# A change to a kernel

A Trainium2 kernel in raw Bass. Each change is traced through the code before it is run; then its result is given, and at the end why.

## The inputs

The reference program's inputs, by name, type and shape:

~~~text
x: float32 [3125, 256]
src: int32 [50000]
dst: int32 [50000]
edge_weight: float32 [50000]
L0_gnn_eps: float32 [1]
L0_gnn_w1: float32 [256, 256]
L0_gnn_b1: float32 [256]
L0_gnn_w2: float32 [256, 256]
L0_gnn_b2: float32 [256]
L1_gnn_W: float32 [4, 256, 64]
L1_gnn_att: float32 [4, 128]
L2_gnn_W1: float32 [256, 256]
L2_gnn_att_src1: float32 [4, 64]
L2_gnn_att_dst1: float32 [4, 64]
L2_gnn_b1: float32 [256]
L2_gnn_W2: float32 [256, 64]
L2_gnn_att_src2: float32 [1, 64]
L2_gnn_att_dst2: float32 [1, 64]
L2_gnn_b2: float32 [64]
L2_gnn_Wf: float32 [64, 256]
L2_gnn_bf: float32 [256]
L3_gnn_wq: float32 [256, 256]
L3_gnn_bq: float32 [256]
L3_gnn_wk: float32 [256, 256]
L3_gnn_bk: float32 [256]
L3_gnn_wv: float32 [256, 256]
L3_gnn_bv: float32 [256]
L3_gnn_ws: float32 [256, 256]
L3_gnn_bs: float32 [256]
L3_gnn_we: float32 [1, 1]
L3_gnn_be: float32 [1]
L3_gnn_g1: float32 [256]
L3_gnn_b1: float32 [256]
L3_gnn_g2: float32 [256]
L3_gnn_b2: float32 [256]
L3_gnn_w_ff1: float32 [256, 512]
L3_gnn_b_ff1: float32 [512]
L3_gnn_w_ff2: float32 [512, 256]
L3_gnn_b_ff2: float32 [256]
~~~

## The kernel

This version passes the check below. Parts that the changes do not touch are left out, as marked.

~~~python
from contextlib import ExitStack
import numpy as np
import concourse.bass as bass
from concourse import mybir
F32 = mybir.dt.float32
I32 = mybir.dt.int32
U8 = mybir.dt.uint8
ALU = mybir.AluOpType
ACT = mybir.ActivationFunctionType
AX = mybir.AxisListType.X
DVE_ENGINE = (mybir.EngineType.DVE,)
PE_ENGINE = (mybir.EngineType.PE,)
P = 128
N, E, D = 3125, 50000, 256
KC = D // P
BLOCKS = -(-N // P)
# ... lines 17 to 19 left out
G = 4
EP = -(-TILES // G)
# ... lines 22 to 24 left out
STEPS = EP * G + BLOCKS - 1
SPARTS = STEPS // G
U = 16
ITERS = STEPS // U
HALF = U // 2
V = 5
VITERS = BLOCKS // V
HEADS, HID = 4, 64
FF = 2 * D
# ... lines 34 to 37 left out
ACCW = D + 2 * HEADS + 1
# ... lines 39 to 41 left out
        self.sem, self.base, total = sem, {}, 0
        for stage, n in totals.items():
            self.base[stage], total = total, total + n
    def at(self, stage, n):
        return self.base[stage] + n
def due(n):
    return not isinstance(n, int) or n > 0
# ... lines 49 to 53 left out
def flow(eng, iters, width, hops, peeled=1):
    blocks = iters * width
    def body(it):
        for v in range(width):
            for lag, work in hops:
                b = width * it + v - lag
                if not isinstance(b, int) or 0 <= b < blocks:
                    work(b, (v - lag) % width, it + (v - lag) // width)
    for it in range(peeled):
# ... lines 63 to 69 stand in the diff
    return isinstance(it, int) and it == 0
def build(nc, x, src, dst, edge_weight, L0_gnn_eps, L0_gnn_w1, L0_gnn_b1, L0_gnn_w2, L0_gnn_b2,
          L1_gnn_W, L1_gnn_att, L2_gnn_W1, L2_gnn_att_src1, L2_gnn_att_dst1, L2_gnn_b1, L2_gnn_W2,
# ... lines 73 to 77 left out
    with ctx:
# ... lines 79 to 88 left out
        ACC = sb("ACC", [P, BLOCKS, ACCW])
        Y = sb("Y", [P, BLOCKS, D])
# ... lines 91 to 94 left out
        nodeA = sb("nodeA", [P, BLOCKS, HEADS])
        nodeB = sb("nodeB", [P, BLOCKS, HEADS])
        nodeC = sb("nodeC", [P, BLOCKS, HEADS])
        rows = sb("rows", [P, U, D + 1])
# ... lines 99 to 104 left out
        LG = sb("LG", [P, STEPS, HEADS])
# ... lines 106 to 110 left out
        LT, FT, BT = (rowbuf[0:SPARTS, i, :].rearrange("p (h j) -> p h j", h=HEADS) for i in range(3))
# ... lines 112 to 122 left out
        inT = flat[:, 0:V * D].rearrange("p (v k n) -> p v k n", v=V, k=KC)
        hidT = flat[:, V * D:V * (D + FF)].rearrange("p (v m n) -> p v m n", v=V, m=FF // P)
        ZW = D + 2 * HEADS
        keys = flat[:, V * (D + FF):V * (2 * D + FF)].rearrange("p (v c) -> p v c", v=V)
        assert V * (2 * D + FF) <= 3 * HEADS * ROW
        midT = {"L0": hidT[:, :, KC:2 * KC, :], "L2b": hidT[:, :, KC:2 * KC, :],
                "L3": keys.rearrange("p v (k n) -> p v k n", k=KC)}
        values = hidT[:, :, 0:KC, :].rearrange("p v m n -> p v (m n)")
# ... lines 131 to 150 left out
        at = [0]
# ... lines 152 to 175 left out
        stat = sb("stat", [P, 3 * V, 6])
        moments = sb("moments", [P, 3 * V, 2])
# ... lines 178 to 192 left out
        w1, w2 = sb("w1", [P, KC, D]), sb("w2", [P, KC, D])
        wz1, wz2 = sb("wz1", [P, KC, ZW]), sb("wz2", [P, KC, ZW])
        wz3 = sb("wz3", [P, KC, HID + 2])
        wf = sb("wf", [HID, D])
        wq, wk = sb("wq", [P, KC, D]), sb("wk", [P, KC, D])
        wv, ws = sb("wv", [P, KC, D]), sb("ws", [P, KC, D])
        wff1, wff2 = sb("wff1", [P, KC, FF]), sb("wff2", [P, FF // P, D])
# ... lines 200 to 202 left out
        bias = {}
# ... lines 204 to 209 left out
        b1c = sb("b1c", [P, KC])
        bff1c = sb("bff1c", [P, FF // P])
        scal = sb("scal", [P, 3])
        PS = [ctx.enter_context(nc.psum_tensor(f"PS{i}", [P, 512], F32)) for i in range(8)]
# ... lines 214 to 235 left out
        WIDTH = {"L0": D, "L1": D, "L2a": D, "L2b": HID, "L3": D + 1}
        EXTRAS = {"L1": HEADS, "L2a": 2 * HEADS + 1, "L2b": 3}
# ... lines 238 to 245 left out
        INPUT, MIDDLE, TERM = 0, V, 2 * V
# ... lines 247 to 254 left out
        def at_block(buf, b):
            return buf[:, bass.ds(b, 1), :].rearrange("p o c -> p (o c)")
        def by_head(table, heads):
            return table[:, 0:BLOCKS * heads].rearrange("p (b h) -> p b h", h=heads)
        def load_blocks(eng, it):
            k = U * it
            _, values = nc.values_load_multi_w_load_instructions(
# ... lines 262 to 264 left out
        def signal(name, totals):
            return Signal(ctx.enter_context(nc.semaphore(name)), totals)
        def each_of(stages, n):
            return {s: n for s in stages}
# ... lines 269 to 274 left out
        DEEP = ["L0", "L2b", "L3"]
        NORMS = {"L0": ("mlp",), "L1": ("gat",), "L2b": ("self",), "L3": ("attended", "fed", "last")}
        NORM_PLACE = {n: V * i for names in NORMS.values() for i, n in enumerate(names)}
# ... lines 278 to 281 left out
        consts_made = signal("consts_made", {"setup": 7})
        setup_v = signal("setup_v", {"setup": 0})
# ... lines 284 to 289 stand in the diff
        onehot_made = signal("onehot_made", each_of(SUMMING, STEPS))
        row_scaled = signal("row_scaled", each_of(SCALED, STEPS))
        extras_put = signal("extras_put", each_of(SCALED, STEPS))
        step_summed = signal("step_summed", each_of(SUMMING, STEPS))
        sum_added = signal("sum_added", each_of(SUMMING, STEPS))
        spread_landed = [signal(f"spread_landed{i}", each_of(SOFTMAX, 16 * ITERS)) for i in range(4)]
        lowhot_made = signal("lowhot_made", each_of(GAT, CHUNKS))
# ... lines 297 to 301 left out
        parts_made = signal("parts_made", each_of(GAT, PARTS_AT))
        query_spread = signal("query_spread", {"L3": STEPS})
        logit_made = signal("logit_made", each_of(GAT, CHUNKS) | {"L3": STEPS})
        edges_stored = signal("edges_stored", {"setup": 16})
        softmax_v = signal("softmax_v", {s: MAXIMA_AT.get(s, SHIFTED_AT[s]) for s in SOFTMAX})
        softmax_p = signal("softmax_p", {s: 5 + len(back_columns(s)) for s in SOFTMAX})
        softmax_a = signal("softmax_a", {s: 2 + len(back_columns(s)) for s in SOFTMAX})
# ... lines 309 to 315 stand in the diff
        branch_made = signal("branch_made", each_of(DEEP, BLOCKS))
        middle_ready = signal("middle_ready", each_of(DEEP, BLOCKS))
        mid_turned = signal("mid_turned", each_of(DEEP, BLOCKS))
        mid_copied = signal("mid_copied", each_of(DEEP, BLOCKS))
        hidden_made = signal("hidden_made", each_of(("L0", "L3"), BLOCKS))
        hidden_acted = signal("hidden_acted", each_of(("L0", "L3"), BLOCKS))
        fed_made = signal("fed_made", {"L3": BLOCKS})
        fed_term_made = signal("fed_term_made", {"L3": BLOCKS})
        last_term_made = signal("last_term_made", {"L3": BLOCKS})
        projected = signal("projected", {"L0": BLOCKS, "L1": BLOCKS, "L2a": BLOCKS, "L2b": 3 * BLOCKS})
        projection_copied = signal("projection_copied", {"L0": BLOCKS, "L1": BLOCKS, "L2a": BLOCKS, "L2b": 3 * BLOCKS})
        norms_of = {}
        for layer, names in NORMS.items():
# ... lines 329 to 331 left out
        kept = signal("kept", each_of(("L0", "L1", "L2b", "L3"), BLOCKS))
# ... lines 333 to 336 left out
        PASSES = [(x, D, None, step_summed, "L0"), (t_z1, D, "L0", row_scaled, "L1"),
# ... lines 338 to 345 left out
        def _(pool):
# ... lines 347 to 352 left out
            def zero_sums(before, stage):
                before()
                nc.gpsimd.memset(ACC[:], 0.0).then_inc(sums_zeroed.sem, 1)
            def power(name):
                sig = norms_of[name]
                def work(b, v, r):
                    i = NORM_PLACE[name] + v
                    pool.wait_ge(sig["variance"].sem, sig["variance"].at(name, b + 1))
                    nc.gpsimd.tensor_tensor(rstd[:, i:i + 1], variance[:, i:i + 1], minus_half[:], ALU.pow)\
                        .then_inc(sig["rstd"].sem, 1)
                return work
            def mlp_term(b, v, r):
                if due(b - V + 1):
                    sig = norms_of["mlp"]["summed"]
                    pool.wait_ge(sig.sem, sig.at("mlp", b - V + 1))
                nc.gpsimd.tensor_tensor(rows[:, TERM + v, 0:D], at_block(X, b), bias["b2"][:], ALU.add)\
                    .then_inc(term_made.sem, 1)
# ... lines 370 to 375 stand in the diff
                nc.gpsimd.tensor_tensor(
                    at_block(ACC, b)[:, 0:D].rearrange("p (h f) -> p h f", h=HEADS),
                    at_block(ACC, b)[:, 0:D].rearrange("p (h f) -> p h f", h=HEADS),
                    at_block(nodeA, b).unsqueeze(2).to_broadcast([P, HEADS, HID]), ALU.mult).then_inc(term_made.sem, 1)
            def scale_loops(b, v, r):
                y = at_block(Y, b).rearrange("p (h f) -> p h f", h=HEADS)
                nc.gpsimd.tensor_tensor(y, y, at_block(nodeB, b).unsqueeze(2).to_broadcast([P, HEADS, HID]),
                                        ALU.mult).then_inc(term_made.sem, 1)
            def self_term(b, v, r):
                nc.gpsimd.tensor_tensor(at_block(X, b), at_block(X, b), bias["bf"][:], ALU.add)\
                    .then_inc(term_made.sem, 1)
            def attended_term(b, v, r):
                nc.gpsimd.tensor_tensor(at_block(Y, b), at_block(X, b), bias["bs"][:], ALU.add)\
# ... lines 389 to 394 stand in the diff
                pool.wait_ge(middle_ready.sem, middle_ready.at("L3", b + 1))
                if due(b - V + 1):
                    sig = norms_of["fed"]["summed"]
                    pool.wait_ge(sig.sem, sig.at("fed", b - V + 1))
                nc.gpsimd.tensor_tensor(rows[:, TERM + v, 0:D], rows[:, MIDDLE + v, 0:D], bias["bff2"][:], ALU.add)\
                    .then_inc(fed_term_made.sem, 1)
            def gather(g):
                table, width, writer, used, stage = PASSES[g]
                if writer:
                    for v in range(V):
                        pool.wait_ge(table_stored[v].sem, table_stored[v].at(writer, TABLE_LOOPS[writer]))
                    if writer in NORMS:
                        pool.wait_ge(kept.sem, kept.at(writer, BLOCKS))
                def body(it):
                    for j in range(U):
                        if j % HALF == 0:
                            if not is_first(it):
                                pool.wait_ge(used.sem, used.at(stage, U * it - U + j + HALF))
                            elif g:
                                _, _, _, before, before_stage = PASSES[g - 1]
                                pool.wait_ge(before.sem, before.at(before_stage, STEPS - U + j + HALF))
                            pool.wait_ge(indices_put.sem, 2 * ITERS * g + j // HALF + 1 + 2 * it)
                            pool.sem_inc(half_opened.sem, 1)
                        pool.indirect_dma_start(
                            out=rows[:, j, 0:width], out_offset=None, in_=table[:, :],
                            in_offset=bass.IndirectOffsetOnAxis(
                                ap=idx[:, j // HALF, j % HALF:j % HALF + 1], axis=0)).then_inc(row_landed[j].sem, 16)
                each(pool, ITERS, body)
            gather(0)
# ... lines 424 to 430 stand in the diff
            flow(pool, VITERS, V, [(0, scale_sums), (1, power("gat"))])
            sig = norms_of["gat"]["summed"]
            zero_sums(lambda: pool.wait_ge(sig.sem, sig.at("gat", BLOCKS)), "L2a")
            gather(2)
            pool.wait_ge(scales_made.sem, scales_made.at("L2a", SCALES["L2a"]))
# ... lines 436 to 447 stand in the diff
            for tile, vec in ((dstI, dst), (srcI, src), (wT, edge_weight)):
                sp.dma_start(tile[0:EFULL, :], vec[0:EFULL * ROW].rearrange("(p j) -> p j", j=ROW))\
# ... lines 450 to 461 left out
            def store(layer, parts, copies):
                def work(b, v, r):
                    sp.wait_ge(projection_copied.sem, projection_copied.at(layer, copies * (b + 1)))
                    for table, rows_of in parts:
                        sp.dma_start(table[bass.ds(b * P, P), :], rows_of(b, v)).then_inc(table_stored[v].sem, 16)
                flow(sp, VITERS, V, [(0, work)])
            def spread_edges(stage):
                def body(it):
                    for s in range(4):
                        c = 4 * it + s
                        if due(c - 3):
# ... lines 473 to 475 left out
                            sp.sem_inc(slot_opened.sem, 1)
# ... lines 477 to 491 left out
                sp.wait_ge(table_stored[v].sem, table_stored[v].at("L2b", TABLE_LOOPS["L2b"]))
            spread_edges("L3")
            def store_out(b, v, r):
                sp.wait_ge(kept.sem, kept.at("L3", b + 1))
                if isinstance(b, int) and b == FULL:
                    sp.dma_start(out[FULL * P:N, :], X[0:REST, FULL, :]).then_inc(out_stored.sem, 16)
                else:
                    sp.dma_start(out[bass.ds(b * P, P), :], at_block(X, b)).then_inc(out_stored.sem, 16)
# ... lines 500 to 502 left out
        def _(dve):
# ... lines 504 to 665 left out
                def body(it):
                    blocks = load_blocks(dve, it)
                    for j in range(U):
                        if j < U - 1:
                            prepare(it, j + 1)
                        elif not is_last(it, ITERS):
                            prepare(it + 1, 0)
                        add(U * it + j, j, blocks[j])
# ... lines 674 to 823 left out
            def scales(stage):
# ... lines 825 to 839 left out
                else:
# ... lines 841 to 860 left out
                    step(vec.tensor_tensor(A, A, C, ALU.mult))
                    step(vec.tensor_tensor(B, B, C, ALU.mult))
                settled()
                assert n[0] == SCALES[stage]
# ... lines 865 to 880 stand in the diff
                    dve.wait_ge(sig["rstd"].sem, sig["rstd"].at(name, b + 1))
                    vec.tensor_scalar(o(b, v), buf(b), moments[:, i, 0:1], rstd[:, i:i + 1], ALU.subtract, ALU.mult)\
                        .then_inc(done.sem, 1)
                return work
# ... lines 885 to 894 stand in the diff
                    dve.wait_ge(sig["centred"].sem, sig["centred"].at(name, b + 1))
                    dve.wait_ge(sig["rstd"].sem, sig["rstd"].at(name, b + 1))
                    vec.scalar_tensor_tensor(o(b, v), buf(b), rstd[:, i:i + 1], term(b), ALU.mult, ALU.add)\
                        .then_inc(done.sem, 1)
                return work
            def x_block(b, v=None):
                return at_block(X, b)
            def acc_block(b, v=None):
                return at_block(ACC, b)[:, 0:D]
            def row_at(place):
                return lambda b, v: rows[:, place + v, 0:D]
            def mlp_input(b, v, r):
                if due(b - V + 1):
                    dve.wait_ge(in_turned.sem, in_turned.at("L0", b - V + 1))
                vec.scalar_tensor_tensor(rows[:, INPUT + v, 0:D], at_block(X, b), onePeps[:], acc_block(b),
                                         ALU.mult, ALU.add).then_inc(input_ready.sem, 1)
            def mlp_sum(b, v, r):
                dve.wait_ge(branch_made.sem, branch_made.at("L0", b + 1))
                dve.wait_ge(term_made.sem, term_made.at("L0", b + 1))
                vec.tensor_tensor(acc_block(b), PS[4 + v % 2][:, 0:D], rows[:, TERM + v, 0:D], ALU.add)\
                    .then_inc(norms_of["mlp"]["summed"].sem, 1)
            def middle_free(layer):
                def work(b, v, r):
                    if due(b - V + 1):
                        dve.wait_ge(mid_turned.sem, mid_turned.at(layer, b - V + 1))
                        if layer == "L3":
                            dve.wait_ge(fed_term_made.sem, fed_term_made.at(layer, b - V + 1))
                        else:
                            dve.wait_ge(kept.sem, kept.at(layer, b - V + 1))
                return work
# ... lines 925 to 932 stand in the diff
            scales("L1")
            def gat_sum(b, v, r):
# ... lines 935 to 992 stand in the diff
            softmax("L3")
            sum_edges("L3")
            scales("L3")
# ... lines 996 to 1005 stand in the diff
                dve.wait_ge(fed_made.sem, fed_made.at("L3", b + 1))
                dve.wait_ge(fed_term_made.sem, fed_term_made.at("L3", b + 1))
                vec.tensor_tensor(acc_block(b), PS[6 + v % 2][:, 0:D], rows[:, TERM + v, 0:D], ALU.add)\
# ... lines 1009 to 1023 stand in the diff
            pe.wait_ge(setup_v.sem, STEP_GE_AT)
            for g in range(G):
                last = mm(PS[0][:, 0:STEPS], ones[0:EP, :], step_ge[:, g, :], start=g == 0, stop=g == G - 1)
            last.then_inc(setup_p.sem, 1)
            pe.wait_ge(setup_v.sem, EDGES_AT)
            for i, t in enumerate((srcT, dstT, wT)):
                for g in range(G):
                    last = mm(PS[1 + i][:, 0:STEPS], t[:, g * P:(g + 1) * P], pick[:, g, :],
                              start=g == 0, stop=g == G - 1)
            last.then_inc(setup_p.sem, 1)
            pe.wait_ge(setup_v.sem, DSTM_AT)
            for g in range(G):
                last = nc.tensor.transpose(PS[4][0:SPARTS, g * P:(g + 1) * P], dstM[:, g::G], ident[:])
            last.then_inc(setup_p.sem, 1)
# ... lines 1038 to 1044 left out
            for i in range(2):
                last = mm(PS[6][0:HEADS, i * SPARTS:(i + 1) * SPARTS], brk[:, i, :], ident[0:SPARTS, 0:SPARTS],
                          start=True, stop=True)
            last.then_inc(setup_p.sem, 1)
            pe.wait_ge(setup_v.sem, PLACES_AT)
            for bank, source in ((1, srcF), (3, dlocF)):
                for g in range(G):
                    last = nc.tensor.transpose(PS[bank][0:SPARTS, g * P:(g + 1) * P], source[:, g::G], ident[:])
            last.then_inc(setup_p.sem, 1)
            pe.wait_ge(setup_v.sem, SETUP_V)
            def sum_edges(stage):
                g = SUM_PASS[stage]
                cols = WIDTH[stage] + EXTRAS.get(stage, 0)
                def body(it):
# ... lines 1059 to 1137 left out
            def turned(layer, place, ready, signal, copied, bank, chunks=KC):
                def work(b, v, r):
                    pe.wait_ge(ready.sem, ready.at(layer, b + 1))
                    if due(b):
                        pe.wait_ge(copied.sem, copied.at(layer, b))
                    for k in range(chunks):
                        last = nc.tensor.transpose(PS[bank][:, k * P:(k + 1) * P],
                                                   rows[:, place + v, k * P:(k + 1) * P], ident[:])
                    last.then_inc(signal.sem, 1)
                return work
            def turned_input(layer, chunks=KC):
                return turned(layer, INPUT, input_ready, in_turned, in_copied, 0, chunks)
            def turned_middle(layer):
                return turned(layer, MIDDLE, middle_ready, mid_turned, mid_copied, 1)
            def product(b, v, bank, left, right, cols, signal):
                for k, (lhsT, rhs) in enumerate(zip(left, right)):
                    last = mm(PS[bank][:, 0:cols], lhsT, rhs, start=k == 0, stop=k == len(left) - 1)
                last.then_inc(signal.sem, 1)
            def projection(layer, source, copied, weights, cols):
                def work(b, v, r):
                    pe.wait_ge(copied.sem, copied.at(layer, b + 1))
                    if due(b - AGE[v] + 1):
                        pe.wait_ge(projection_copied.sem, projection_copied.at(layer, b - AGE[v] + 1))
                    product(b, v, 6 + v % 2, [source[:, v, k, :] for k in range(KC)],
                            [weights[:, k, 0:cols] for k in range(KC)], cols, projected)
                return work
            def hidden(layer, source, copied, weights, mids):
                def work(b, v, r):
                    pe.wait_ge(copied.sem, copied.at(layer, b + 1))
                    if due(b - AGE[v] + 1):
                        pe.wait_ge(hidden_acted.sem, hidden_acted.at(layer, b - AGE[v] + 1))
                    for m in range(mids):
                        for k in range(KC):
                            last = mm(PS[2 + v % 2][:, m * P:(m + 1) * P], weights[:, k, m * P:(m + 1) * P],
                                      source[:, v, k, :], start=k == 0, stop=k == KC - 1)
                    last.then_inc(hidden_made.sem, 1)
                return work
            def from_hidden(layer, weights, mids, bank, added, signal):
                sig = norms_of[added]["summed"]
                def work(b, v, r):
                    pe.wait_ge(hidden_acted.sem, hidden_acted.at(layer, b + 1))
                    if due(b - AGE[v] + 1):
                        pe.wait_ge(sig.sem, sig.at(added, b - AGE[v] + 1))
                    product(b, v, bank + v % 2, [hidT[:, v, m, :] for m in range(mids)],
                            [weights[:, m, :] for m in range(mids)], D, signal)
                return work
            def branch(layer, left, right, bank, banks, added):
                sig = norms_of[added]["summed"]
                def work(b, v, r):
                    age = AGE[v] if banks == 2 else 1
                    pe.wait_ge(in_copied.sem, in_copied.at(layer, b + 1))
                    if due(b - age + 1):
                        pe.wait_ge(sig.sem, sig.at(added, b - age + 1))
                    product(b, v, bank + v % banks, left(v), right, D, branch_made)
                return work
            def queries_keys_values(b, v, r):
                pe.wait_ge(mid_copied.sem, mid_copied.at("L2b", b + 1))
                for i, w in enumerate((wq, wk, wv)):
                    if due(3 * b + i - 4):
                        pe.wait_ge(projection_copied.sem, projection_copied.at("L2b", 3 * b + i - 4))
                    for k in range(KC):
                        last = mm(PS[3 + (3 * v + i) % 5][:, 0:D], midT["L2b"][:, v, k, :], w[:, k, :],
                                  start=k == 0, stop=k == KC - 1)
                    last.then_inc(projected.sem, 1)
            def sums_done(stage):
# ... lines 1203 to 1213 stand in the diff
            sum_edges("L1")
            sums_done("L1")
            flow(pe, VITERS, V, [(0, turned_input("L1")), (1, projection("L1", inT, in_copied, wz2, ZW))])
            pe.wait_ge(projection_copied.sem, projection_copied.at("L1", BLOCKS))
# ... lines 1218 to 1221 left out
            flow(pe, VITERS, V, [(0, turned_input("L2a")), (1, projection("L2a", inT, in_copied, wz3, HID + 2))])
            pe.wait_ge(projection_copied.sem, projection_copied.at("L2a", BLOCKS))
            logits_gat("L2b")
# ... lines 1225 to 1244 stand in the diff
            def put_indices(k, half):
                cols = bass.ds(k, HALF)
                sc.activation(idx[:, half, :], srcK[:, cols], ACT.Copy).then_inc(indices_put.sem, 1)
# ... lines 1248 to 1250 left out
            def edge_loop(g, per_step):
                def body(it):
                    for j in range(U):
                        if per_step:
                            per_step(it, j)
                        if j % HALF == HALF - 1:
                            for i in range(j + 1 - HALF, j + 1):
                                landed(act, g, it, i)
                            put_indices(U * it + U + j + 1 - HALF, j // HALF)
                each(act, ITERS, body)
            def sum_edges(stage):
# ... lines 1262 to 1264 left out
                width, extra = WIDTH[stage], EXTRAS[stage]
# ... lines 1266 to 1273 left out
            def logits_gat(stage):
# ... lines 1275 to 1281 left out
                def body(it):
# ... lines 1283 to 1312 left out
            def copied(layer, o, turned_by, signal, used, bank, chunks=KC, width=P):
                def work(b, v, r):
                    act.wait_ge(turned_by.sem, turned_by.at(layer, b + 1))
                    if due(b - V + 1):
                        used(b - V + 1)
                    sc.activation(o[0:width, v, 0:chunks, :], PS[bank][0:width, 0:chunks * P]
                                  .rearrange("p (k n) -> p k n", k=chunks), ACT.Copy).then_inc(signal.sem, 1)
                return work
            def copied_input(layer, used, chunks=KC, width=P):
                return copied(layer, inT, in_turned, in_copied, used, 0, chunks, width)
            def copied_middle(layer, used):
                return copied(layer, midT[layer], mid_turned, mid_copied, used, 1)
            def activate(layer, mids, func, biases, used):
                def work(b, v, r):
                    act.wait_ge(hidden_made.sem, hidden_made.at(layer, b + 1))
                    if due(b - V + 1):
                        act.wait_ge(used.sem, used.at(layer, b - V + 1))
                    for m in range(mids):
                        last = sc.activation(hidT[:, v, m, :], PS[2 + v % 2][:, m * P:(m + 1) * P], func, bias=biases[:, m:m + 1])
                    last.then_inc(hidden_acted.sem, 1)
                return work
            def copy_out(layer, cols, tabs):
                h = (cols - tabs) // 2
                def work(b, v, r):
                    act.wait_ge(projected.sem, projected.at(layer, b + 1))
                    bank = PS[6 + v % 2]
                    sc.activation(at_block(by_head(tabS, h), b), bank[:, tabs:tabs + h], ACT.Copy)
                    sc.activation(at_block(by_head(tabD, h), b), bank[:, tabs + h:cols], ACT.Copy)
                    sc.activation(at_block(Y, b)[:, 0:tabs], bank[:, 0:tabs], ACT.Copy).then_inc(projection_copied.sem, 1)
                return work
            def scales(stage):
                heads = HEADS_OF[stage]
                act.wait_ge(scales_made.sem, scales_made.at(stage, 7))
                for t in (nodeA, nodeB):
                    sc.activation(t[:, :, 0:heads], t[:, :, 0:heads], ACT.Exp).then_inc(scales_exp.sem, 1)
            def keep_input(b, v, r):
# ... lines 1349 to 1355 stand in the diff
            def stage_input(b, v, r):
                if due(b - V + 1):
                    act.wait_ge(in_turned.sem, in_turned.at("L3", b - V + 1))
                sc.activation(rows[:, INPUT + v, 0:D], at_block(X, b), ACT.Copy).then_inc(input_ready.sem, 1)
            def by(signal, layer, times=1):
                return lambda n: act.wait_ge(signal.sem, signal.at(layer, times * n))
# ... lines 1362 to 1374 stand in the diff
            scales("L2a")
            flow(act, VITERS, V, [(0, clip), (1, copied_input("L2a", by(projected, "L2a"))), (2, copy_out("L2a", HID + 2, HID))])
            logits_gat("L2b")
            softmax("L2b")
# ... lines 1379 to 1392 stand in the diff
          "L3_gnn_wk", "L3_gnn_bk", "L3_gnn_wv", "L3_gnn_bv", "L3_gnn_ws", "L3_gnn_bs", "L3_gnn_we", "L3_gnn_be",
          "L3_gnn_g1", "L3_gnn_b1", "L3_gnn_g2", "L3_gnn_b2", "L3_gnn_w_ff1", "L3_gnn_b_ff1", "L3_gnn_w_ff2",
# ... lines 1395 to 1408 left out
~~~

## The check

Each version is built for the chip and then run in the instruction-level simulator with its race detector on. The run must end, and the outputs must be finite and agree with the reference within bounds. A version can fail by a data race, a semaphore race, a deadlock, NaN or inf, wrong values, a read of memory that it has not written, or a refusal by the build. The simulator fills memory that was never written with NaN and refuses most reads of bytes that still belong to an earlier tile.

## Change 1, to the kernel above

~~~diff
--- before.py
+++ after.py
@@ -63,7 +63,10 @@
         body(it)
     with eng.Fori(peeled, iters) as it:
         body(it)
-    body(iters)
+    most = max(lag for lag, _ in hops)
+    assert most <= width * peeled
+    for it in range(iters, iters + -(-most // width)):
+        body(it)
 def is_last(it, iters):
     return isinstance(it, int) and it == iters - 1
 def is_first(it):
@@ -284,6 +287,8 @@
         setup_p = signal("setup_p", {"setup": 0})
         indices_put = signal("indices_put", {"all": 0})
         slot_opened = signal("slot_opened", {"all": 0})
+        wait_carried = signal("wait_carried", {"all": 0})
+        pool_wait_carried = signal("pool_wait_carried", {"all": 0})
         half_opened = signal("half_opened", {"all": 0})
         row_landed = [signal(f"row_landed{j}", {"all": 0}) for j in range(U)]
         sums_zeroed = signal("sums_zeroed", each_of(SUMMING, 1))
@@ -309,7 +314,9 @@
         scales_made = signal("scales_made", SCALES)
         scales_exp = signal("scales_exp", each_of(("L2a", "L2b"), 2))
         term_made = signal("term_made", each_of(LAYERS, BLOCKS))
-        combined = signal("combined", {"L2a": 3 * BLOCKS, "L2b": 2 * BLOCKS, "L3": BLOCKS})
+        sums_scaled = signal("sums_scaled", each_of(("L2a", "L2b", "L3"), BLOCKS))
+        loop_added = signal("loop_added", each_of(("L2a", "L2b"), BLOCKS))
+        bias_added = signal("bias_added", {"L2a": BLOCKS})
         input_ready = signal("input_ready", each_of(LAYERS, BLOCKS))
         in_turned = signal("in_turned", each_of(LAYERS, BLOCKS))
         in_copied = signal("in_copied", each_of(LAYERS, BLOCKS))
@@ -370,6 +377,7 @@
             def keep(layer):
                 def work(b, v, r):
                     pool.wait_ge(middle_ready.sem, middle_ready.at(layer, b + 1))
+                    pool.sem_inc(pool_wait_carried.sem, 1)
                     nc.gpsimd.tensor_copy(at_block(X, b), rows[:, MIDDLE + v, 0:D]).then_inc(kept.sem, 1)
                 return work
             def scale_sums(b, v, r):
@@ -389,6 +397,7 @@
                     .then_inc(term_made.sem, 1)
             def last_term(b, v, r):
                 pool.wait_ge(input_ready.sem, input_ready.at("L3", b + 1))
+                pool.sem_inc(pool_wait_carried.sem, 1)
                 nc.gpsimd.tensor_tensor(at_block(X, b), at_block(X, b), bias["h2"][:], ALU.add)\
                     .then_inc(last_term_made.sem, 1)
             def fed_term(b, v, r):
@@ -424,7 +433,7 @@
             pool.wait_ge(sum_added.sem, sum_added.at("L0", STEPS))
             pool.wait_ge(features_in.sem, 32)
             pool.wait_ge(weights_in.sem, 16 * len(weight_loads))
-            flow(pool, VITERS, V, [(0, mlp_term), (2, power("mlp")), (2, keep("L0"))], 2)
+            flow(pool, VITERS, V, [(0, mlp_term), (3, power("mlp")), (5, keep("L0"))], 2)
             zero_sums(lambda: pool.wait_ge(input_ready.sem, input_ready.at("L0", BLOCKS)), "L1")
             gather(1)
             pool.wait_ge(scales_made.sem, scales_made.at("L1", SCALES["L1"]))
@@ -436,12 +445,12 @@
             flow(pool, VITERS, V, [(0, scale_loops)])
             zero_sums(lambda: pool.wait_ge(input_ready.sem, input_ready.at("L2a", BLOCKS)), "L2b")
             gather(3)
-            flow(pool, VITERS, V, [(0, self_term), (2, power("self")), (2, keep("L2b"))])
+            flow(pool, VITERS, V, [(0, self_term), (1, power("self")), (2, keep("L2b"))])
             gather(4)
             gather(5)
             pool.wait_ge(sum_added.sem, sum_added.at("L3", STEPS))
-            flow(pool, VITERS, V, [(0, attended_term), (1, last_term), (2, power("attended")), (2, fed_term),
-                                   (4, power("fed")), (4, power("last"))], 2)
+            flow(pool, VITERS, V, [(0, attended_term), (1, power("attended")), (5, power("fed")), (6, power("last")),
+                                   (1, last_term), (2, fed_term)], 2)
         @block.sync
         def _(sp):
             sp.wait_ge(edges_padded.sem, edges_padded.at("setup", 1))
@@ -865,16 +874,27 @@
             def statistics(name, buf):
                 sig = norms_of[name]
                 def work(b, v, r):
+                    dve.wait_ge(sig["summed"].sem, sig["summed"].at(name, b + 1))
+                    dve.sem_inc(wait_carried.sem, 1)
+                    vec.bn_stats(stat[:, NORM_PLACE[name] + v, :], buf(b)).then_inc(sig["stats"].sem, 1)
+                return work
+            def mean_variance(name):
+                sig = norms_of[name]
+                def work(b, v, r):
                     i = NORM_PLACE[name] + v
-                    dve.wait_ge(sig["summed"].sem, sig["summed"].at(name, b + 1))
-                    vec.bn_stats(stat[:, i, :], buf(b)).then_inc(sig["stats"].sem, 1)
                     dve.wait_ge(sig["stats"].sem, sig["stats"].at(name, b + 1))
+                    dve.sem_inc(wait_carried.sem, 1)
                     vec.bn_aggr(moments[:, i, :], stat[:, i, :]).then_inc(sig["moments"].sem, 1)
+                return work
+            def add_eps(name):
+                sig = norms_of[name]
+                def work(b, v, r):
+                    i = NORM_PLACE[name] + v
                     dve.wait_ge(sig["moments"].sem, sig["moments"].at(name, b + 1))
                     vec.tensor_scalar(variance[:, i:i + 1], moments[:, i, 1:2], EPS, None, ALU.add)\
                         .then_inc(sig["variance"].sem, 1)
                 return work
-            def apply(name, buf, o, done, layer):
+            def apply(name, buf, o, done):
                 sig = norms_of[name]
                 def work(b, v, r):
                     i = NORM_PLACE[name] + v
@@ -885,10 +905,11 @@
             def centre(name, buf, gain):
                 sig = norms_of[name]
                 def work(b, v, r):
+                    dve.wait_ge(sig["moments"].sem, sig["moments"].at(name, b + 1))
                     vec.scalar_tensor_tensor(buf(b), buf(b), moments[:, NORM_PLACE[name] + v, 0:1], gain[:],
                                              ALU.subtract, ALU.mult).then_inc(sig["centred"].sem, 1)
                 return work
-            def finish(name, buf, term, o, done, layer):
+            def finish(name, buf, term, o, done):
                 sig = norms_of[name]
                 def work(b, v, r):
                     i = NORM_PLACE[name] + v
@@ -925,8 +946,9 @@
             sum_edges("L0")
             dve.wait_ge(sum_added.sem, sum_added.at("L0", STEPS))
             dve.wait_ge(features_in.sem, 32)
-            flow(dve, VITERS, V, [(0, mlp_input), (2, mlp_sum), (2, statistics("mlp", acc_block)), (2, middle_free("L0")),
-                                  (2, apply("mlp", acc_block, row_at(MIDDLE), middle_ready, "L0"))], 2)
+            flow(dve, VITERS, V, [(3, mlp_sum), (3, statistics("mlp", acc_block)), (4, middle_free("L0")),
+                                  (4, apply("mlp", acc_block, row_at(MIDDLE), middle_ready)),
+                                  (3, mean_variance("mlp")), (0, mlp_input), (3, add_eps("mlp"))], 2)
             logits_gat("L1")
             softmax("L1")
             sum_edges("L1")
@@ -935,58 +957,68 @@
                 dve.wait_ge(term_made.sem, term_made.at("L1", b + 1))
                 vec.tensor_tensor(at_block(X, b), at_block(X, b), acc_block(b), ALU.add)\
                     .then_inc(norms_of["gat"]["summed"].sem, 1)
-            def input_free(layer, extra=None):
-                def work(b, v, r):
-                    if due(b - V + 1):
-                        dve.wait_ge(in_turned.sem, in_turned.at(layer, b - V + 1))
-                        if layer == "L1":
-                            dve.wait_ge(kept.sem, kept.at(layer, b - V + 1))
-                return work
-            flow(dve, VITERS, V, [(0, gat_sum), (0, statistics("gat", x_block)), (1, input_free("L1")),
-                                  (1, apply("gat", x_block, row_at(INPUT), input_ready, "L1"))])
+            def input_free(b, v, r):
+                if due(b - V + 1):
+                    dve.wait_ge(in_turned.sem, in_turned.at("L1", b - V + 1))
+                    dve.wait_ge(kept.sem, kept.at("L1", b - V + 1))
+            flow(dve, VITERS, V, [(0, gat_sum), (0, statistics("gat", x_block)), (1, input_free),
+                                  (1, apply("gat", x_block, row_at(INPUT), input_ready)),
+                                  (0, mean_variance("gat")), (0, add_eps("gat"))])
             logits_gat("L2a")
             softmax("L2a")
             sum_edges("L2a")
             scales("L2a")
-            def self_combine(b, v, r):
-                a = acc_block(b)
-                ah = a.rearrange("p (h f) -> p h f", h=HEADS)
+            def self_scale(b, v, r):
+                ah = acc_block(b).rearrange("p (h f) -> p h f", h=HEADS)
                 vec.tensor_tensor(ah, ah, at_block(nodeA, b).unsqueeze(2).to_broadcast([P, HEADS, HID]), ALU.mult)\
-                    .then_inc(combined.sem, 1)
-                dve.wait_ge(combined.sem, combined.at("L2a", 3 * b + 1))
+                    .then_inc(sums_scaled.sem, 1)
+            def self_add(b, v, r):
+                dve.wait_ge(sums_scaled.sem, sums_scaled.at("L2a", b + 1))
                 dve.wait_ge(term_made.sem, term_made.at("L2a", b + 1))
-                vec.tensor_tensor(a, a, at_block(Y, b), ALU.add).then_inc(combined.sem, 1)
-                dve.wait_ge(combined.sem, combined.at("L2a", 3 * b + 2))
-                vec.tensor_tensor(a, a, bias["b3"][:], ALU.add).then_inc(combined.sem, 1)
-            flow(dve, VITERS, V, [(0, self_combine)])
+                vec.tensor_tensor(acc_block(b), acc_block(b), at_block(Y, b), ALU.add).then_inc(loop_added.sem, 1)
+            def self_bias(b, v, r):
+                dve.wait_ge(loop_added.sem, loop_added.at("L2a", b + 1))
+                vec.tensor_tensor(acc_block(b), acc_block(b), bias["b3"][:], ALU.add).then_inc(bias_added.sem, 1)
+            flow(dve, VITERS, V, [(0, self_scale), (1, self_bias), (0, self_add)])
             logits_gat("L2b")
             softmax("L2b")
             sum_edges("L2b")
             scales("L2b")
-            def self_combine_out(b, v, r):
-                a, y = at_block(ACC, b)[:, 0:HID], at_block(Y, b)[:, 0:HID]
-                vec.tensor_scalar(a, a, at_block(nodeA, b)[:, 0:1], None, ALU.mult).then_inc(combined.sem, 1)
-                dve.wait_ge(combined.sem, combined.at("L2b", 2 * b + 1))
-                vec.scalar_tensor_tensor(a, y, at_block(nodeB, b)[:, 0:1], a, ALU.mult, ALU.add).then_inc(combined.sem, 1)
-                dve.wait_ge(combined.sem, combined.at("L2b", 2 * b + 2))
+            def sums_block(b):
+                return at_block(ACC, b)[:, 0:HID]
+            def out_scale(b, v, r):
+                vec.tensor_scalar(sums_block(b), sums_block(b), at_block(nodeA, b)[:, 0:1], None, ALU.mult)\
+                    .then_inc(sums_scaled.sem, 1)
+            def out_add(b, v, r):
+                dve.wait_ge(sums_scaled.sem, sums_scaled.at("L2b", b + 1))
+                vec.scalar_tensor_tensor(sums_block(b), at_block(Y, b)[:, 0:HID], at_block(nodeB, b)[:, 0:1], sums_block(b),
+                                         ALU.mult, ALU.add).then_inc(loop_added.sem, 1)
+            def out_bias(b, v, r):
+                dve.wait_ge(loop_added.sem, loop_added.at("L2b", b + 1))
                 if due(b - V + 1):
                     dve.wait_ge(in_turned.sem, in_turned.at("L2b", b - V + 1))
-                vec.tensor_tensor(rows[:, INPUT + v, 0:HID], a, bias["b4"][:], ALU.add).then_inc(input_ready.sem, 1)
+                vec.tensor_tensor(rows[:, INPUT + v, 0:HID], sums_block(b), bias["b4"][:], ALU.add)\
+                    .then_inc(input_ready.sem, 1)
             def self_sum(b, v, r):
                 dve.wait_ge(branch_made.sem, branch_made.at("L2b", b + 1))
                 dve.wait_ge(term_made.sem, term_made.at("L2b", b + 1))
                 vec.tensor_tensor(acc_block(b), PS[2][:, 0:D], at_block(X, b), ALU.add)\
                     .then_inc(norms_of["self"]["summed"].sem, 1)
-            def add_biases(b, v, r):
-                for i, (w, o) in enumerate((("bq", at_block(Y, b)), ("bk", keys[:, v, :]), ("bv", values[:, v, :]))):
+            def add_bias(i, w, o):
+                def work(b, v, r):
                     dve.wait_ge(projected.sem, projected.at("L2b", 3 * b + i + 1))
                     if i == 1 and due(b - V + 1):
                         dve.wait_ge(table_stored[v].sem, table_stored[v].at("L2b", 32 * r))
-                    vec.tensor_tensor(o, PS[3 + (3 * v + i) % 5][:, 0:D], bias[w][:], ALU.add)\
+                    vec.tensor_tensor(o(b, v), PS[3 + (3 * v + i) % 5][:, 0:D], bias[w][:], ALU.add)\
                         .then_inc(projection_copied.sem, 1)
-            flow(dve, VITERS, V, [(0, self_combine_out), (3, add_biases), (1, self_sum), (1, statistics("self", acc_block)),
-                                  (1, middle_free("L2b")),
-                                  (1, apply("self", acc_block, row_at(MIDDLE), middle_ready, "L2b"))])
+                return work
+            flow(dve, VITERS, V, [(1, self_sum), (4, add_bias(0, "bq", lambda b, v: at_block(Y, b))),
+                                  (1, statistics("self", acc_block)),
+                                  (4, add_bias(1, "bk", lambda b, v: keys[:, v, :])),
+                                  (0, out_scale), (1, mean_variance("self")),
+                                  (4, add_bias(2, "bv", lambda b, v: values[:, v, :])),
+                                  (1, add_eps("self")), (0, out_add), (0, out_bias), (1, middle_free("L2b")),
+                                  (1, apply("self", acc_block, row_at(MIDDLE), middle_ready))])
             for v in range(V):
                 dve.wait_ge(table_stored[v].sem, table_stored[v].at("L2b", TABLE_LOOPS["L2b"]))
             logits_dot("L3")
@@ -996,10 +1028,10 @@
             def attended(b, v, r):
                 dve.wait_ge(term_made.sem, term_made.at("L3", b + 1))
                 vec.scalar_tensor_tensor(acc_block(b), acc_block(b), at_block(nodeA, b)[:, 0:1], at_block(Y, b),
-                                         ALU.mult, ALU.add).then_inc(combined.sem, 1)
+                                         ALU.mult, ALU.add).then_inc(sums_scaled.sem, 1)
             def attended_sum(b, v, r):
                 dve.wait_ge(branch_made.sem, branch_made.at("L3", b + 1))
-                dve.wait_ge(combined.sem, combined.at("L3", b + 1))
+                dve.wait_ge(sums_scaled.sem, sums_scaled.at("L3", b + 1))
                 vec.tensor_tensor(acc_block(b), PS[4 + v % 2][:, 0:D], acc_block(b), ALU.add)\
                     .then_inc(norms_of["attended"]["summed"].sem, 1)
             def fed_sum(b, v, r):
@@ -1009,15 +1041,16 @@
                     .then_inc(norms_of["fed"]["summed"].sem, 1)
             def last_term_ready(b, v, r):
                 dve.wait_ge(last_term_made.sem, last_term_made.at("L3", b + 1))
-            flow(dve, VITERS, V, [(0, attended),
-                                  (1, attended_sum), (1, statistics("attended", acc_block)),
-                                  (1, centre("attended", acc_block, bias["g1"])), (1, middle_free("L3")),
-                                  (1, finish("attended", acc_block, lambda b: bias["h1"][:], row_at(MIDDLE), middle_ready, "L3")),
-                                  (3, fed_sum), (3, statistics("fed", acc_block)),
-                                  (3, centre("fed", acc_block, bias["g2"])), (3, last_term_ready),
-                                  (3, finish("fed", acc_block, x_block, acc_block, norms_of["last"]["summed"], "L3")),
-                                  (3, statistics("last", acc_block)),
-                                  (3, apply("last", acc_block, x_block, kept, "L3"))], 2)
+            flow(dve, VITERS, V, [(1, attended_sum), (5, fed_sum), (1, statistics("attended", acc_block)),
+                                  (5, statistics("fed", acc_block)), (6, statistics("last", acc_block)),
+                                  (1, mean_variance("attended")), (5, mean_variance("fed")), (6, mean_variance("last")),
+                                  (1, add_eps("attended")), (5, add_eps("fed")), (6, add_eps("last")),
+                                  (1, centre("attended", acc_block, bias["g1"])), (5, centre("fed", acc_block, bias["g2"])),
+                                  (1, middle_free("L3")),
+                                  (1, finish("attended", acc_block, lambda b: bias["h1"][:], row_at(MIDDLE), middle_ready)),
+                                  (0, attended), (5, last_term_ready),
+                                  (5, finish("fed", acc_block, x_block, acc_block, norms_of["last"]["summed"])),
+                                  (6, apply("last", acc_block, x_block, kept))], 2)
         @block.tensor
         def _(pe):
             mm = nc.tensor.matmul
@@ -1203,11 +1236,10 @@
                 pe.wait_ge(sum_added.sem, sum_added.at(stage, STEPS))
             sum_edges("L0")
             sums_done("L0")
-            flow(pe, VITERS, V, [(0, turned_input("L0")),
-                                 (3, projection("L0", midT["L0"], mid_copied, wz1, ZW)),
-                                 (1, from_hidden("L0", w2, KC, 4, "mlp", branch_made)),
-                                 (0, hidden("L0", inT, in_copied, w1, KC)),
-                                 (2, turned_middle("L0"))], 2)
+            flow(pe, VITERS, V, [(0, turned_input("L0")), (1, hidden("L0", inT, in_copied, w1, KC)),
+                                 (2, from_hidden("L0", w2, KC, 4, "mlp", branch_made)),
+                                 (5, projection("L0", midT["L0"], mid_copied, wz1, ZW)),
+                                 (4, turned_middle("L0"))], 2)
             pe.wait_ge(projection_copied.sem, projection_copied.at("L0", BLOCKS))
             logits_gat("L1")
             softmax("L1")
@@ -1225,20 +1257,19 @@
             softmax("L2b")
             sum_edges("L2b")
             sums_done("L2b")
-            flow(pe, VITERS, V, [(0, turned_input("L2b", 1)), (3, queries_keys_values),
-                                 (0, branch("L2b", lambda v: [inT[0:HID, v, 0, :]], [wf[:]], 2, 1, "self")),
-                                 (1, turned_middle("L2b"))])
+            flow(pe, VITERS, V, [(0, turned_input("L2b", 1)), (3, turned_middle("L2b")),
+                                 (1, branch("L2b", lambda v: [inT[0:HID, v, 0, :]], [wf[:]], 2, 1, "self")),
+                                 (4, queries_keys_values)])
             pe.wait_ge(projection_copied.sem, projection_copied.at("L2b", 3 * BLOCKS))
             logits_dot("L3")
             softmax("L3")
             sum_edges("L3")
             sums_done("L3")
-            flow(pe, VITERS, V, [(0, turned_input("L3")),
-                                 (2, hidden("L3", midT["L3"], mid_copied, wff1, FF // P)),
-                                 (0, branch("L3", lambda v: [inT[:, v, k, :] for k in range(KC)],
+            flow(pe, VITERS, V, [(0, turned_input("L3")), (3, turned_middle("L3")),
+                                 (4, hidden("L3", midT["L3"], mid_copied, wff1, FF // P)),
+                                 (1, branch("L3", lambda v: [inT[:, v, k, :] for k in range(KC)],
                                             [ws[:, k, :] for k in range(KC)], 4, 2, "attended")),
-                                 (1, turned_middle("L3")),
-                                 (2, from_hidden("L3", wff2, FF // P, 6, "fed", fed_made))], 2)
+                                 (5, from_hidden("L3", wff2, FF // P, 6, "fed", fed_made))], 2)
         @block.scalar
         def _(act):
             sc = nc.scalar
@@ -1349,7 +1380,7 @@
                 act.wait_ge(input_ready.sem, input_ready.at("L1", b + 1))
                 sc.activation(at_block(X, b), rows[:, INPUT + v, 0:D], ACT.Copy).then_inc(kept.sem, 1)
             def clip(b, v, r):
-                act.wait_ge(combined.sem, combined.at("L2a", 3 * b + 3))
+                act.wait_ge(bias_added.sem, bias_added.at("L2a", b + 1))
                 if due(b - V + 1):
                     act.wait_ge(in_turned.sem, in_turned.at("L2a", b - V + 1))
                 sc.activation(rows[:, INPUT + v, 0:D], at_block(ACC, b)[:, 0:D], ACT.Relu).then_inc(input_ready.sem, 1)
@@ -1362,13 +1393,13 @@
             edge_loop(0, None)
             act.wait_ge(edges_stored.sem, 16)
             act.wait_ge(weights_in.sem, 16 * len(weight_loads))
-            flow(act, VITERS, V, [(0, copied_input("L0", by(hidden_made, "L0"))), (3, copy_out("L0", ZW, D)),
-                                  (0, activate("L0", KC, ACT.Relu, b1c, branch_made)),
-                                  (2, copied_middle("L0", by(projected, "L0")))], 2)
+            flow(act, VITERS, V, [(0, copied_input("L0", by(hidden_made, "L0"))),
+                                  (1, activate("L0", KC, ACT.Relu, b1c, branch_made)), (5, copy_out("L0", ZW, D)),
+                                  (4, copied_middle("L0", by(projected, "L0")))], 2)
             logits_gat("L1")
             softmax("L1")
             sum_edges("L1")
-            flow(act, VITERS, V, [(0, keep_input), (0, copied_input("L1", by(projected, "L1"))), (1, copy_out("L1", ZW, D))])
+            flow(act, VITERS, V, [(0, copied_input("L1", by(projected, "L1"))), (1, keep_input), (1, copy_out("L1", ZW, D))])
             logits_gat("L2a")
             softmax("L2a")
             sum_edges("L2a")
@@ -1379,14 +1410,14 @@
             sum_edges("L2b")
             scales("L2b")
             flow(act, VITERS, V, [(0, copied_input("L2b", by(branch_made, "L2b"), 1, HID)),
-                                  (1, copied_middle("L2b", by(projected, "L2b", 3)))])
+                                  (3, copied_middle("L2b", by(projected, "L2b", 3)))])
             edge_loop(LOGIT_PASS["L3"], None)
             softmax("L3")
             sum_edges("L3")
             act.wait_ge(sum_added.sem, sum_added.at("L3", STEPS))
             flow(act, VITERS, V, [(0, stage_input), (1, copied_input("L3", by(branch_made, "L3"))),
-                                  (3, activate("L3", FF // P, ACT.Gelu_apprx_tanh, bff1c, fed_made)),
-                                  (2, copied_middle("L3", by(hidden_made, "L3")))], 2)
+                                  (4, copied_middle("L3", by(hidden_made, "L3"))),
+                                  (5, activate("L3", FF // P, ACT.Gelu_apprx_tanh, bff1c, fed_made))], 2)
 INPUTS = ["x", "src", "dst", "edge_weight", "L0_gnn_eps", "L0_gnn_w1", "L0_gnn_b1", "L0_gnn_w2", "L0_gnn_b2",
           "L1_gnn_W", "L1_gnn_att", "L2_gnn_W1", "L2_gnn_att_src1", "L2_gnn_att_dst1", "L2_gnn_b1", "L2_gnn_W2",
           "L2_gnn_att_src2", "L2_gnn_att_dst2", "L2_gnn_b2", "L2_gnn_Wf", "L2_gnn_bf", "L3_gnn_wq", "L3_gnn_bq",
~~~

### Trace

1. The hunks, in order.
   - `flow`: the tail `body(iters)` becomes `-(-most // width)` tail trips, with an assert on `most`.
   - Signals: `wait_carried` and `pool_wait_carried` are new. `combined` splits into `sums_scaled`, `loop_added` and `bias_added`.
   - Pool: `keep` and `last_term` gain a `sem_inc`. Lags change for L0 (0, 3, 5), L2b (0, 1, 2) and L3 (up to 6), touching `rstd`, `variance`, `X`, and `rows` at MIDDLE and TERM.
   - DVE: `statistics` splits into `statistics`, `mean_variance` and `add_eps`. `centre` waits on moments. Every flow is reordered, touching `stat`, `moments`, `variance`, `ACC`, `rows`, and PS banks 2 to 7.
   - DVE, L2a and L2b: the combine functions split into three hops each, and `add_biases` into three `add_bias`.
   - PE: lags and order change in the L0, L2b and L3 flows (PS 0 to 7).
   - ACT: `clip` waits on `bias_added`. Lags change for L0, L1, L2b and L3.

2. `flow` bounds. `BLOCKS` = 25, `V` = 5, `VITERS` = 5. L3 has `most` = 6 and `peeled` = 2, so 6 <= 10 holds and the tail trips are it = 5 and 6. Block 24 at lag 6 falls at step 30, which is it = 6, v = 0. Inside `Fori` the smallest b is 10 - 6 = 4 and the largest is 24. For L2b, `most` = 4 and `peeled` = 1: b runs from 1, and the tail trip it = 5 reaches step 29, past the needed 28. No block is lost.

3. Early dynamic waits. In L2b `due` is true for any register b, so b = 1 in `add_bias` waits `table_stored[v].at("L2b", 32 * r)` with r = 1 + (-4 // 5) = 0, the stage's base. `3 * b + i - 4` is -1 at b = 1, i = 0, and L2b's base in `projection_copied` is 75, so 74 is already met. These close.

4. L0, written by global step t. DVE runs `mlp_sum(t-3)`, `statistics(t-3)`, `apply(t-4)`, `mean_variance(t-3)`, `mlp_input(t)`, `add_eps(t-3)`. PE runs `turned_input(t)`, `hidden(t-1)`, `from_hidden(t-2)`, `projection(t-5)`, `turned_middle(t-4)`. Can `mlp_sum` block `mlp_input`? At t = 3, `mlp_sum(0)` needs `branch_made` 1, made by PE at step 2. PE step 2 first needs `input_ready` 3, from `mlp_input(2)` at DVE step 2. The producer lies one step back, so there is no cycle. `apply(b)` at step b+4 needs Pool's `power(b)` at step b+3, fed by `add_eps(b)` at DVE step b+3. That closes too.

5. L0 reuse. `add_eps(b+5)` overwrites `variance` at step b+8, and DVE has by then passed `apply(b)`'s rstd wait at step b+4. `mlp_term(b+5)` waits for mlp summed b+1 before rewriting TERM. `zero_sums("L1")` waits only for `input_ready`, but Pool's preceding `keep(24)` has waited `middle_ready` 25, so the last `apply` read of `ACC` is done.

6. L1. DVE: `gat_sum(t)`, `statistics(t)`, `apply(t-1)`, then `mean_variance(t)`, `add_eps(t)`. `apply(b)` needs `power(b)` on Pool step b+1, after `scale_sums(b+1)`; its variance came at DVE step b. `keep_input` moved to lag 1 on ACT, behind `copied_input(b+1)`. That needs `apply(b+1)`, whose `input_free` needs only kept b-3. It closes.

7. L2a. `self_add(b)` waits `sums_scaled` b+1, `self_bias(b)` at step b+1 waits `loop_added` b+1, and `clip` waits `bias_added.at("L2a", b + 1)`. Each name is incremented by the hop before it, with 25 per stage. Clean.

8. L2b orders.
   - DVE, step t: `(1, self_sum)`, `(4, add_bias(0,...))`, `(1, statistics(...))`, `(4, add_bias(1,...))`, `(0, out_scale)`, ..., `(0, out_add)`, `(0, out_bias)`, ...
   - PE, step t: `(0, turned_input("L2b", 1))`, `(3, turned_middle("L2b"))`, `(1, branch("L2b", ...))`, `(4, queries_keys_values)`.

   Branch moved from lag 0 to lag 1, while `self_sum` stayed at lag 1 and moved ahead of the input hops. Can the two streams pass each other?

9. Step 0 by hand. On DVE only lag-0 hops run: `out_scale(0)`, `out_add(0)`, and `out_bias(0)`, which brings `input_ready` to L2b base + 1. PE runs `turned_input(0)`; `branch` has b = -1 and is skipped. ACT runs `copied_input(0)`, giving `in_copied` base + 1.

10. Step 1. DVE's first hop is `self_sum(0)`: `dve.wait_ge(branch_made.sem, branch_made.at("L2b", b + 1))`, so base + 1. Only `branch(0)` makes it, through `product(..., branch_made)` on PE step 1. PE's first hop of that step is `turned_input(1)`: `pe.wait_ge(ready.sem, ready.at(layer, b + 1))` with `ready` = `input_ready`, so base + 2. The only L2b increment of `input_ready` is `out_bias`, and the second one is `out_bias(1)`, on DVE step 1 after `self_sum(0)`. So DVE waits for PE's `branch(0)`, PE waits for DVE's `out_bias(1)`, and each producer stands behind the other's wait.

11. Can either wait be met otherwise? The L2b base of `input_ready` is 75 (L0, L1, L2a), each counted exactly 25, so no surplus reaches 77. `branch_made` starts L2b at 25, exactly L0's count. Could a queue step over the wait? The Trainium skill gives the vector engine a strict FIFO and lets the tensor engine pull only weight loads ahead, with matmuls in program order. The waits sit in the instruction streams, and it = 0 is peeled, so both targets are plain integers. The cycle holds on every schedule.

12. L3, briefly. `attended_sum(t-1)` also leads on DVE and `branch` is lag 1 on PE. There `input_ready` comes from ACT's `stage_input`, not from DVE, so the same cycle does not form. `fed_sum(b)` at step b+5 needs `from_hidden(b)` at PE step b+5, whose inputs come from `finish(b+2)` at DVE step b+3 or earlier. No second cycle appears.

13. Weighing. L0, L1 and L2a show no fault in the printed lines, so execution reaches L2b. There DVE stops at `self_sum(0)` and PE at `turned_input(1)`, before any L2b output. The forecast is a certain deadlock, ahead of any possible race later on.

Verdict before the run: it deadlocks (chance of passing: 3 in 100).

### Result

The version deadlocked.

~~~text
DeadlockException: Deadlock detected!
simulate(): machine quiescent with 14 timeline(s) still parked — deadlock:
  Core 0: DVE waits for PE, PE waits for DVE.
  The program has branches, so an instruction said to be still to come may never run.
  Core 0: DVE is stuck at I-8298 (EventSemaphore, just before kernel.py:1005): branch_made (Sem160) is 25 and must be >= 26. PE I-15224 (Matmult, kernel.py:1187) would add 1, but comes 2 instructions after I-15221, where PE is stuck; 24 more instructions would 
~~~

## Trying a fix

Step 10 found it: DVE at I-8298 is `self_sum(0)`, `branch_made` 25 of 26; PE at I-15221 stands before I-15224, `branch(0)`. `add_bias(0)` and `queries_keys_values(0)` would repeat it at step 4. A repair must put `turned_input` behind both; reordering PE alone keeps every lag.

~~~diff
--- before.py
+++ after.py
@@ -1258,7 +1258,7 @@
             sum_edges("L2b")
             sums_done("L2b")
-            flow(pe, VITERS, V, [(0, turned_input("L2b", 1)), (3, turned_middle("L2b")),
+            flow(pe, VITERS, V, [(3, turned_middle("L2b")),
                                  (1, branch("L2b", lambda v: [inT[0:HID, v, 0, :]], [wf[:]], 2, 1, "self")),
-                                 (4, queries_keys_values)])
+                                 (4, queries_keys_values), (0, turned_input("L2b", 1))])
             pe.wait_ge(projection_copied.sem, projection_copied.at("L2b", 3 * BLOCKS))
             logits_dot("L3")
~~~

At step t the first three PE hops need only results of earlier DVE and ACT steps, so `self_sum` and all three `add_bias` hops pass, `out_bias(t)` follows, and `turned_input(t)` closes the step. Counts, banks and lags stay as they were. Traced again, L3 shows no such cycle. The remaining risk is a race in a later stage, or in left-out lines, that the deadlock hid; it is judged smaller than the chance of a pass. Chance of passing: 80 in 100.

The patched version passed the check.

The pass confirms that the new PE order breaks the cycle; the patched version was not run on a chip. The second slip, at `add_bias(0)`, was never run alone. "must put `turned_input` behind both" is too strong: by the printed code, the three `out_` hops ahead of `self_sum` on DVE would also break it (not run). It cures the fault and keeps every lag, but gives up starting PE's step with `turned_input`.

## Why change 1 failed

The rule comes from the code: waits stand in each engine's program order, so a hop cannot run before a wait queued ahead of it. The Trainium skill gives VectorE a strict FIFO and lets TensorE pull only weight loads ahead, so a chip would hang too (not run). Before the change, `branch` at lag 0 and `self_combine_out` ahead of `self_sum` protected these lines.

The trace in hindsight. Steps 8 to 11 decided it, and step 10 names the cycle. The trace stops at step 1 and so misses that `queries_keys_values`, behind the same `turned_input`, would have closed a second one. Step 6 is false in "needs only kept b-3": `input_free` also waits for `in_turned` at b-3. The conclusion there stands, since that wait is met as early. Step 11's base of 75 for `input_ready` rests on the left-out order of LAYERS. The first run's reaching L2b shows that L0, L1 and L2a do not block it. The patch leaves the L3 flows alone and the patched version passed, which agrees with step 12's finding of no cycle in L3. Step 12 is false in saying that the inputs of `from_hidden(b)` come from `finish(b+2)`: they come from `finish(b)`, and `finish(b+2)` feeds `turned_middle(b+2)`, which stands ahead of `from_hidden(b)` in the same PE step. Both `finish` hops lie in DVE steps before that of `fed_sum(b)`, so the conclusion stands.

To carry over. When a hop of a software pipeline is re-lagged or reordered, write out each engine's steps in order, until every hop runs and every reuse wait is in force. Check that no wait on one engine needs, directly or through other engines, a hop queued behind a wait for something that the first engine issues only after its own wait.
